# A change to a kernel

A Trainium2 kernel in raw Bass. Each change is traced through the code before it is run; then its result is given, and at the end why.

## The inputs

From the reference program:

~~~python
kernel_name = 'mk_sandwich_d1_jaxref_r8_802bb1'
~~~

The reference program's inputs, by name, type and shape:

~~~text
L0_attn_x: float32 [16, 512, 128]
L0_attn_in_proj_w: float32 [128, 512]
L0_attn_conv_w: float32 [256, 4]
L0_attn_conv_b: float32 [256]
L0_attn_x_proj_w: float32 [256, 40]
L0_attn_dt_proj_w: float32 [8, 256]
L0_attn_dt_proj_b: float32 [256]
L0_attn_A_log: float32 [256, 16]
L0_attn_D_param: float32 [256]
L0_attn_out_proj_w: float32 [256, 128]
L0_ffn_wqkv: float32 [2, 128, 1536]
L0_ffn_q_scale: float32 [2, 64]
L0_ffn_k_scale: float32 [2, 64]
L0_ffn_wo: float32 [2, 512, 128]
L0_ffn_ln_g: float32 [2, 128]
L0_ffn_ln_b: float32 [2, 128]
L0_ffn_w1: float32 [2, 128, 682]
L0_ffn_b1: float32 [2, 682]
L0_ffn_w2: float32 [2, 341, 128]
L0_ffn_b2: float32 [2, 128]
~~~

## The kernel

This version passes the check below. Parts that the changes do not touch are left out, as marked.

~~~python
from contextlib import ExitStack
import numpy as np
import concourse.bass as bass
from concourse import mybir
F32 = mybir.dt.float32
BF16 = mybir.dt.bfloat16
I32 = mybir.dt.int32
ALU = mybir.AluOpType
ACT = mybir.ActivationFunctionType
AX = mybir.AxisListType.X
B, T, D = 16, 512, 128
P = 128
# ... lines 13 to 18 stand in the diff
HID = 341
HCH = [(0, 128), (128, 128), (256, HID - 256)]
EPS = 1e-5
NEG = -1.0e30
# ... lines 23 to 42 stand in the diff
        self.sem, self.per, self.step = sem, per, step
    def __call__(self, b, i=0):
        return self.sem, (b * self.per + i + 1) * self.step
class Engine:
    def __init__(self, e):
        self.e, self.seen, self.table = e, {}, None
    def wait_ge(self, sem, value):
        if self.seen.get(sem.num, 0) < value:
            self.seen[sem.num] = value
            self.e.wait_ge(sem, value)
    def use_table(self, name):
        if self.table != name:
            self.table = name
            self.e.preload_act_table_set(name)
def weave(word, **streams):
    for part in word.split():
# ... lines 59 to 63 left out
def build(nc, a, out):
    with ExitStack() as ctx:
        def sb(name, shape, dt=F32):
            return ctx.enter_context(nc.sbuf_tensor(name, shape, dt))
        def sig(name, per, step=1):
            return Signal(ctx.enter_context(nc.semaphore(name)), per, step)
        mb = [ctx.enter_context(nc.psum_tensor(f"f_bank{n}", [P, T], F32)) for n in range(4)]
        lb = [ctx.enter_context(nc.psum_tensor(f"b_bank{n}", [P, T], F32)) for n in range(4)]
# ... lines 72 to 87 stand in the diff
        wo = sb("wo", [P, DEPTH, NC, D])
        ln_g = sb("ln_g", [P, DEPTH])
        ln_b = sb("ln_b", [P, DEPTH])
        w1 = sb("w1", [P, DEPTH, 2 * HID])
# ... lines 92 to 111 stand in the diff
            def __init__(self, n, banks, qr, kr, q_t, sq, m1, m2):
                self.banks = banks
                self.h_t = sb(f"h_t{n}", [P, T])
                self.sq, self.m1, self.m2, self.qr, self.kr, self.q_t = sq, m1, m2, qr, kr, q_t
                self.ss = sb(f"ss{n}", [P, 2, NT, HEADS])
                self.rn = sb(f"rn{n}", [P, 2, NT, HEADS])
                self.rn_t = sb(f"rn_t{n}", [P, 2, NT, HEADS])
                self.rq8 = sb(f"rq8{n}", [P, NT, HEADS])
                self.v = sb(f"v{n}", [P, NT, HEADS, DH + 1])
                self.vs = sb(f"vs{n}", [P, NT, HEADS, DH + 1])
                self.k_t = sb(f"k_t{n}", [P, NC, WIN + T])
                self.mx = sb(f"mx{n}", [P, HEADS, NT])
# ... lines 124 to 130 stand in the diff
                self.squared, self.summed = s("squared", 8), s("summed", 8)
                self.v_copied = s("v_copied", 4)
                self.rotated, self.added, self.last_added = s("rotated", 8), s("added", 7), s("last_added", 1)
                self.k_norm_step, self.q_norm_step = s("k_norm_step", 12), s("q_norm_step", 13)
                self.k_normed = s("k_normed", 4)
                self.qk_turned, self.qk_copied = s("qk_turned", 8), s("qk_copied", 8)
                self.v_shifted = [s("v_shifted_up", 1, 16), s("v_shifted_down", 1, 16)]
                self.scored, self.peaked, self.biased = s("scored", 8), s("peaked", 8), s("biased", 8)
                self.weighed, self.p_turned = s("weighed", 8), s("p_turned", 8)
                self.p_copied, self.p_copied_act = s("p_copied", 6), s("p_copied_act", 2)
                self.valued, self.inverted, self.o_done = s("valued", 8), s("inverted", 8), s("o_done", 8)
                self.o_turned, self.o_copied = s("o_turned", 4), s("o_copied", 4)
                self.wo_done, self.x_added = s("wo_done", 1), s("x_added", 1)
            def p_ready(self, b, hd):
                if hd % 4 == 3:
                    return self.p_copied_act(b, hd // 4)
                return self.p_copied(b, hd - hd // 4)
        class Norm:
            def __init__(self, n, per):
# ... lines 150 to 153 left out
                self.stats = sig(f"stats{n}", per)
                self.aggregated = sig(f"aggregated{n}", per)
# ... lines 156 to 163 stand in the diff
        nf, nb_, ne = Norm("_front", 2), Norm("_back", 3), Norm("_enter", 1)
        rot = big["kr1"][:, 0:2, :].rearrange("p c (a t d) -> p (c a) t d", a=2, t=NT)
        q_flat = big["q_t1"][:, :, :].rearrange("p c n -> p (c n)")
        n_pad = NCONV - 1 + T
# ... lines 168 to 184 stand in the diff
        e_turned, e_copied = sig("e_turned", 1), sig("e_copied", 1)
# ... lines 186 to 200 stand in the diff
        f_shifted, f_left, f_right = sig("f_shifted", 2), sig("f_left", 2), sig("f_right", 2)
        f_normed, f_turned, f_copied = sig("f_normed", 2), sig("f_turned", 2), sig("f_copied", 2)
# ... lines 203 to 205 left out
        w_loaded, tables_loaded = sig("w_loaded", 1, 16), sig("tables_loaded", 1, 16)
        a_exp, tables_made = sig("a_exp", 1), sig("tables_made", 1)
        first_loads = [
            (ident[:, :], a["c_ident"]),
# ... lines 210 to 224 stand in the diff
            (w1[:, :, :], a["L0_ffn_w1"].rearrange("l p n -> p l n")),
# ... lines 226 to 230 left out
        for l in range(DEPTH):
            more_loads.append((wo[:, l, :, :], a["L0_ffn_wo"][l, :, :].rearrange("(c p) n -> p c n", p=P)))
            for c, (c0, n) in enumerate(HCH):
                more_loads.append((w2[0:n, l, c, :], a["L0_ffn_w2"][l, c0:c0 + n, :]))
# ... lines 235 to 247 stand in the diff
                op = e.bn_stats(w.stat[:, t, :], src(t))
            op.then_inc(w.stats.sem, 1)
        def dve_norm_scale(E, e, w, b, i):
# ... lines 251 to 255 left out
            e.tensor_scalar(w.ve[:, :], w.mv[:, :, 1], EPS, None, ALU.add).then_inc(w.eps_added.sem, 1)
# ... lines 257 to 264 left out
        def pe_turn(e, bank, src):
# ... lines 266 to 276 stand in the diff
            dve_norm_stats(e, ne, b, 0, lambda t: x_in[:, t, :])
# ... lines 278 to 280 left out
            if b > 1:
                E.wait_ge(*wb.x_added(b - 2))
# ... lines 283 to 286 left out
            for h in range(NH2):
                E.wait_ge(*tap_made(b, h))
                for k in range(NCONV - 1):
                    if k:
                        E.wait_ge(*conv_step(b, 3 * h + k - 1))
# ... lines 292 to 313 stand in the diff
                E.wait_ge(*dt_log(b, h))
                E.wait_ge(*dt_clipped(b, h))
                e.tensor_tensor(dt[:, h, :], dt[:, h, :], dt_abs[:, h, :], ALU.add).then_inc(dt_made.sem, 1)
# ... lines 317 to 325 stand in the diff
            yield
            E.wait_ge(*e_copied(b))
            for i, bank in enumerate((B1, B0, B1, B0)):
                if i > 1:
                    E.wait_ge(*tap_made(b, i - 2))
                e.matmul(bank[:, :], w_in[:, i * P:(i + 1) * P], xn_t, start=True,
                         stop=True).then_inc(in_projected.sem, 1)
# ... lines 333 to 349 stand in the diff
            yield
            for h, bank in enumerate((B1, B0)):
# ... lines 352 to 354 left out
                e.activation(cv[:, h, :], bank[:, :], ACT.Identity, bias=conv_b[:, h:h + 1],
# ... lines 356 to 363 stand in the diff
            for h in range(NH2):
                E.wait_ge(*conv_step(b, 3 * h + 2))
# ... lines 366 to 378 stand in the diff
                e.activation(dt_abs[:, h, :], bank[:, :], ACT.Abs, bias=dt_b[:, h:h + 1]).then_inc(dt_size.sem, 1)
                yield
            E.use_table(EXP_LN)
            for h in range(NH2):
                E.wait_ge(*dt_size(b, h))
                e.activation(dt_abs[:, h, :], dt_abs[:, h, :], ACT.Exp, scale=-1.0).then_inc(dt_exp.sem, 1)
            for h in range(NH2):
                E.wait_ge(*dt_exp(b, h))
# ... lines 387 to 484 stand in the diff
            yield
            dve_norm_scale(E, e, nf, b, 1)
# ... lines 487 to 489 left out
            dve_normalise(E, e, nf, b, 1, lambda t: x2_next[:, t, :],
                          lambda t: x1_next[:, t, :]).then_inc(x2_made.sem, 1)
# ... lines 492 to 512 stand in the diff
            E.wait_ge(*y_normed(b))
# ... lines 514 to 516 left out
            e.tensor_tensor(x1_next[:, :, :], m_ln[:, :, :], x_in[:, :, :], ALU.add).then_inc(x1_made.sem, 1)
# ... lines 518 to 523 left out
        RING = (1, 2, 3, 1, 2, 3, 1, 2)
        TURNED_IN = (0, 0, 0, 0, 1, 2, 0, 3)
        def pe_attention(E, e, b, w, l, x):
            L0, L1, L2, L3 = w.banks
            def project(t, part):
                if part == 2:
                    i, bank = (2, 5, 7, 9)[t], L0
# ... lines 531 to 534 left out
                else:
                    k = t if part else 4 + t
                    bank = w.banks[RING[k]]
                    if k > 2:
                        E.wait_ge(*w.rotated(b, k - 3))
# ... lines 540 to 546 stand in the diff
                elif t < 3:
# ... lines 548 to 554 left out
                elif n == 6:
# ... lines 556 to 562 stand in the diff
            E.wait_ge(*w.h_copied(b))
            if w is wb and b < B - 1:
                E.wait_ge(*du_made(b + 1, 1))
# ... lines 566 to 578 left out
            for i in range(HEADS + 2):
                if i < HEADS:
                    hd, bank = i, (L0, L1)[i % 2]
# ... lines 582 to 629 left out
        def act_attention(E, e, b, w, l):
            L0, L1, L2, L3 = w.banks
# ... lines 632 to 634 left out
            e.activation(w.h_t[DH:, 1:T], L0[DH:, 0:T - 1], ACT.Copy).then_inc(w.h_copied.sem, 1)
            yield
            if w is wb and b < B - 1:
                E.wait_ge(*du_made(b + 1, 1))
            def square(k):
# ... lines 640 to 642 left out
                e.activation(w.sq[:, k % 2, :], w.banks[RING[k]][:, :], ACT.Square).then_inc(w.squared.sem, 1)
            def value(t):
                E.wait_ge(*w.projected(b, (2, 5, 7, 9)[t]))
                e.activation(w.v[:, t, :, 0:DH], heads(L0[:, :]), ACT.Copy).then_inc(w.v_copied.sem, 1)
            def channel_major(n):
# ... lines 648 to 653 stand in the diff
                             (value, 2), (square, 5), (value, 3), (square, 6), (channel_major, 0), (channel_major, 1),
# ... lines 655 to 660 left out
            for i in range(HEADS + 1):
                if i < HEADS:
                    hd, bank = i, (L0, L1)[i % 2]
# ... lines 664 to 682 left out
        def dve_attention(E, e, b, w, l, x):
# ... lines 684 to 714 left out
            def rotate(t, part, norms=()):
                k = t if part else 4 + t
                bank = w.banks[RING[k]]
                E.wait_ge(*w.squared(b, k))
                e.tensor_reduce(w.ss[:, part, t, :], heads(w.sq[:, t % 2, :]), AX, ALU.add).then_inc(w.summed.sem, 1)
# ... lines 720 to 728 left out
                e.tensor_tensor(halves(w.m2[:, t % 2, :]), halves(bank[:, :])[:, :, ::-1, :], table[1],
                                ALU.mult).then_inc(w.rotated.sem, 1)
# ... lines 731 to 738 stand in the diff
            for t in range(NT):
                yield from rotate(t, 1)
# ... lines 741 to 747 left out
            for i in range(HEADS + 2):
                if i < HEADS:
                    hd, bank = i, (L0, L1)[i % 2]
# ... lines 751 to 766 left out
                if i > 1:
                    hd = i - 2
                    E.wait_ge(*w.valued(b, hd))
                    e.reciprocal(w.rd[:, hd, :], ot[:, :, DH]).then_inc(w.inverted.sem, 1)
                    yield
                    E.wait_ge(*w.inverted(b, hd))
                    e.tensor_tensor(w.o[:, :, hd * DH:(hd + 1) * DH], ot[:, :, 0:DH],
                                    w.rd[:, hd, :].unsqueeze(2).to_broadcast([P, NT, DH]),
                                    ALU.mult).then_inc(w.o_done.sem, 1)
                    yield
            E.wait_ge(*w.wo_done(b))
            e.tensor_tensor(x[:, :, :], x[:, :, :], tm(L3), ALU.add).then_inc(w.x_added.sem, 1)
            yield
        def pool_attention(E, e, b, w):
# ... lines 781 to 787 stand in the diff
                E.wait_ge(*w.added(b, t))
                e.tensor_tensor(heads(w.kr[:, t, :]), heads(w.kr[:, t, :]),
                                w.rn[:, 1, t, :].unsqueeze(2).to_broadcast([P, HEADS, DH]),
                                ALU.mult).then_inc(w.k_normed.sem, 1)
# ... lines 792 to 805 left out
        def sp_attention(E, e, b, w):
            E.wait_ge(*w.v_copied(b, 3))
            e.dma_start(w.vs[0:WIN, 1:NT, :, :], w.v[WIN:, 0:NT - 1, :, :]).then_inc(w.v_shifted[0].sem, 16)
            yield
            e.dma_start(w.vs[WIN:, :, :, :], w.v[0:WIN, :, :, :]).then_inc(w.v_shifted[1].sem, 16)
            yield
        def pe_feed_forward(E, e, b, l):
# ... lines 813 to 816 left out
            e.matmul(sh[:, 1:, :], shift[:, 1, :], xa[:, 0:NT - 1, DH:], start=False, stop=True,
                     skip_group_check=True).then_inc(f_shifted.sem, 1)
# ... lines 819 to 823 left out
            for c, (c0, n) in enumerate(HCH):
# ... lines 825 to 833 left out
                e.matmul(L0[0:n, :], w1[:, l, c0:c0 + n], h2_t, start=True, stop=True).then_inc(a_projected.sem, 1)
                yield
# ... lines 836 to 844 stand in the diff
            L0, L1 = lb[0], lb[1]
            sh = L0[:, 0:NT * DH].rearrange("p (t d) -> p t d", t=NT)
# ... lines 847 to 849 left out
            e.activation(h2[:, :, DH:], sh, ACT.Copy).then_inc(f_right.sem, 1)
            yield
            E.wait_ge(*f_turned(b, l))
            e.activation(h2_t, L1[:, :], ACT.Identity, bias=ln_b[:, l:l + 1],
                         scale=ln_g[:, l:l + 1]).then_inc(f_copied.sem, 1)
# ... lines 855 to 939 left out
        def sp_first(E, e):
            for dst, src in first_loads:
                e.dma_start(dst, src, allow_slow_non_contiguous=True).then_inc(w_loaded.sem, 16)
        def sp_tables(E, e):
            for dst, src in more_loads:
                e.dma_start(dst, src, allow_slow_non_contiguous=True).then_inc(tables_loaded.sem, 16)
        def dve_first(E, e):
            e.memset(half[:, :], -0.5)
            for w in (wf, wb):
                e.memset(w.h_t[DH:, 0:1], 0.0)
# ... lines 950 to 973 stand in the diff
            def body(e):
                E = Engine(e)
                for k in range(-2, B):
# ... lines 977 to 979 left out
                    weave(ORDER[name],
                          B=(back if k >= 0 else none)(E, e, k),
# ... lines 982 to 984 left out
        with nc.Block() as block:
            block.sync(lambda e: sp_first(Engine(e), e))
# ... lines 987 to 1000 stand in the diff
        with nc.Block() as block:
# ... lines 1002 to 1010 left out
def constants():
    f = np.float32
    c = {"c_ident": np.eye(P, dtype=f)}
    sh = np.zeros((2, P, P), f)
# ... lines 1015 to 1021 stand in the diff
    m = np.zeros((P, NT, P), bool)
# ... lines 1023 to 1049 left out
~~~

## The check

Each version is built for the chip and then run in the instruction-level simulator with its race detector on. The run must end, and the outputs must be finite and agree with the reference within bounds. A version can fail by a data race, a semaphore race, a deadlock, NaN or inf, wrong values, a read of memory that it has not written, or a refusal by the build. The simulator fills memory that was never written with NaN and refuses most reads of bytes that still belong to an earlier tile. The race detector takes semaphore waits and drains, with what follows from them, as order. Queue order serves between TensorE's matmuls and transposes, except in the row-tile case below; on another engine it does not order a compute instruction's write after an earlier compute instruction's read, whatever the distance. It also counts as data races, when nothing orders them, two engines on one PSUM bank and 32-partition quadrant, reads included; two matmuls from different row tiles of one tiling mode into one bank and quadrant; and two Pool instructions in which different Q7 cores both read or both write the same 16 partitions, the cores being counted from each operand's start partition. A wait on an engine's compute instruction covers its earlier compute instructions. Most reads of SBUF or PSUM bytes last written under another tensor's name are refused, padding included.

## Change 1, to the kernel above

~~~diff
--- before.py
+++ after.py
@@ -13,6 +13,7 @@
 NT = T // P
 DI, NH2 = 256, 2
 NS, NCONV, RANK = 16, 4, 8
+NG, NSCAN, SLOTS = DI // 16, 32, 3
 DEPTH, HEADS, DH, WIN = 2, 8, 64, 64
 INNER = HEADS * DH
 NC = INNER // P
@@ -23,20 +24,11 @@
 MAGIC = 0x5F3759DF
 EXP_LN, GELU, SILU = "natural_log_exp_and_others", "gelu_and_others", "silu_and_others"
 ORDER = {
-    "pe": (
-        "F3 B1 F9 B1 F1 B1 F3 B1 F1 B1 F8 B2 F1 B1 F5 B1 F6 B1 F2 B1 F1 B1 F9 B1 F2 B1 F2 B1 F3 B1 F5 B2 F1 B1 F1 "
-        "B1 F1 B1 F1 B4 F1 B1 F1 B1 F1 B1 F1 B1 F2 B1 F2 B1 F2 B1 F2 B4 F1 B4 F2 B6 F1 B5 F3 B2 F2 B1 F1 B2 F1 B2 "
-        "F2 B1 F3 B1 E1 F2 E2 F4 B1 E1 F1 B1 F1 E1 F4 E1 B1 F4 E2 F1 B4 F2 B1 F3"),
-    "act": (
-        "F7 B2 F6 B2 F7 B1 F1 B1 F9 B1 F2 B1 F1 B1 F8 B1 F3 B3 F4 B10 F2 B1 F2 B2 F2 B1 F1 B1 F4 B1 F1 B2 F2 B3 "
-        "F2 B2 F1 B1 F2 B1 F3 B1 F1 B3 F2 E1 B1 F1 E4 F2 B1 F1 E1 F2 E1 F1 B1 E2 B1 E1 B1 E1 F4"),
-    "dve": (
-        "B2 F7 B1 F2 B1 F2 B1 F14 B1 F2 B1 F4 B1 F4 B1 F10 B1 F2 B1 F2 B1 F2 B1 F2 B1 F2 B1 F2 B1 F2 B1 F2 B1 F3 "
-        "B1 F1 B2 F1 B11 F2 B4 F1 B4 F2 B2 F1 E1 B7 F1 B1 F2 B1 F1 B1 F1 B1 F1 B1 F2 B1 F1 B1 F1 B1 F2 B1 F1 B2 "
-        "F1 B1 F3 B1 F3 B1 F3 B2 F1 B1 F2 B1 F2 B2 F2 B7 F2 E1 B5 F1 B7 F1 B2 F2 B3 F2 B1 F1 B1 F5 B1 F2 B1 F11 "
-        "B1 E1 F2 B1 F3 B1 F2 B1 F3 B1 F1 E1 F3 E4 F2 E1 F11 E2 F2 E1 B1 E1 F1 B1 F1 B1 E1 B5 F1"),
-    "pool": "F3 B1 F20 B1 F6 B1 F1 B1 F4 B2 F2 B2 F1 B4 F11 E1 B1 E1 B1 E3",
-    "sp": "E1 B1 F2 B2",
+    "pe": "B1 F1 E1",
+    "act": "B1 F1 E1",
+    "dve": "B1 F1 E1",
+    "pool": "B1 F1 E1",
+    "sp": "B1 F1 E1",
 }
 class Signal:
     def __init__(self, sem, per, step=1):
@@ -72,16 +64,16 @@
         ident = sb("ident", [P, P])
         identb = sb("identb", [P, P], BF16)
         shift = sb("shift", [P, 2, P])
-        selb = sb("selb", [96, 2 * NS], BF16)
+        sel = sb("sel", [P, 2, 32])
         maskb = sb("maskb", [P, NT * P], BF16)
         half = sb("half", [P, NT])
         w_in = sb("w_in", [P, 2 * DI])
         conv_w = sb("conv_w", [P, NH2, NCONV])
         conv_b = sb("conv_b", [P, NH2])
         w_x = sb("w_x", [P, NH2, RANK + 2 * NS])
-        w_dt = sb("w_dt", [2 * NS + RANK, DI])
+        w_dt = sb("w_dt", [P, DI])
         dt_b = sb("dt_b", [P, NH2])
-        a_neg = sb("a_neg", [P, NH2, NS])
+        a_neg = sb("a_neg", [P, NSCAN])
         d_par = sb("d_par", [P, NH2])
         w_out = sb("w_out", [P, NH2, D])
         wqkv = sb("wqkv", [P, DEPTH, 3 * INNER])
@@ -92,20 +84,16 @@
         b1 = sb("b1", [P, DEPTH, 6])
         w2 = sb("w2", [P, DEPTH, 3, D])
         tab = sb("tab", [P, DEPTH, 4, NT, DH])
-        scl = sb("scl", [P, DEPTH, 4, DH])
         x_in = sb("x_in", [P, NT, D])
-        u = sb("u", [P, NH2, T])
-        zs = sb("zs", [P, NH2, T])
-        bc3 = sb("bc3", [96, T], BF16)
-        dt = sb("dt", [P, NH2, T])
-        du = sb("du", [P, NH2, T])
-        da = sb("da", [P, 2, NH2, T])
-        dbu = sb("dbu", [P, NH2, T])
-        hs = sb("hs", [P, 2, NH2, T])
-        cs = sb("cs", [P, 2, T])
-        gy = sb("gy", [P, 2, NH2, T])
-        m_ln = gy[:, 0, 0, :].rearrange("p (t d) -> p t d", t=NT)
-        yg = hs[:, 0, :, :]
+        u_both = sb("u", [P, 2, NH2, T])
+        zs_both = sb("zs", [P, 2, NH2, T])
+        spread = sb("spread", [P, SLOTS, 2, T])
+        scl = spread[:, 0, 0, :].rearrange("p (l q d) -> p l q d", l=DEPTH, q=4)
+        c_all = sb("c_all", [P, 2, T])
+        da = sb("da", [P, 4, T])
+        hs = sb("hs", [P, 4, T])
+        gy = sb("gy", [P, 8, T])
+        m_ln = gy[:, 0, :].rearrange("p (t d) -> p t d", t=NT)
         x1_next = sb("x1_next", [P, NT, D])
         x2_next = sb("x2_next", [P, NT, D])
         class Attention:
@@ -124,7 +112,7 @@
                 self.nb = sb(f"nb{n}", [P, HEADS, NT])
                 self.rd = sb(f"rd{n}", [P, HEADS, NT])
                 self.pr = m1[:, :, :].rearrange("p b (t k) -> p b t k", t=NT)
-                self.p_t, self.o, self.o_t = m2, qr, q_t
+                self.p_t, self.o, self.o_t = m2, kr, q_t
                 s = lambda name, per, step=1: sig(f"{name}{n}", per, step)
                 self.x_turned, self.h_copied = s("x_turned", 1), s("h_copied", 1)
                 self.projected = s("projected", 12)
@@ -156,8 +144,8 @@
                 self.eps_added = sig(f"eps_added{n}", per)
                 self.scaled = sig(f"scaled{n}", per)
         flat2 = lambda x: x[:, :, :, :].rearrange("p a b n -> p (a b) n")
-        wf = Attention(0, mb, qr=flat2(da), kr=flat2(hs), q_t=flat2(gy), sq=dbu, m1=cs, m2=sb("m20", [P, 2, T]))
-        big = {n: sb(n, [P, NC, T]) for n in ("qr1", "kr1", "q_t1")}
+        wf = Attention(0, mb, qr=da, kr=hs, q_t=gy[:, 0:4, :], sq=gy[:, 4:6, :], m1=gy[:, 6:8, :], m2=c_all)
+        big = {n: sb(n, [P, c, T]) for n, c in (("qr1", 2), ("kr1", NC), ("q_t1", NC))}
         mid = {n: sb(n, [P, 2, T]) for n in ("sq1", "m11", "m21")}
         wb = Attention(1, lb, qr=big["qr1"], kr=big["kr1"], q_t=big["q_t1"], sq=mid["sq1"], m1=mid["m11"],
                        m2=mid["m21"])
@@ -168,17 +156,17 @@
         x_pad = q_flat[:, 0:NH2 * n_pad].rearrange("p (h n) -> p h n", h=NH2)
         e_xn = q_flat[:, NH2 * n_pad:NH2 * n_pad + T].rearrange("p (t d) -> p t d", t=NT)
         xn_t = big["qr1"][:, 1, :]
-        bc_r1 = big["qr1"][0:32, 2, :]
-        dt_r = big["qr1"][0:2 * NS + RANK, 3, :]
-        bc_mid = mid["sq1"][0:32, 0, 0:T // 2].bitcast(BF16)
+        dt_r = q_flat[0:RANK, NH2 * n_pad:NH2 * n_pad + T]
         cv, dt_abs = mid["m11"], mid["m21"]
-        a_log = big["kr1"][:, 2:4, 0:NS]
+        dt, du = wb.k_t[:, 0:2, WIN:], wb.k_t[:, 2:4, WIN:]
+        mask_f = big["kr1"][:, 3, :]
+        a_log = big["kr1"][:, 2, 0:NSCAN]
         x_cur = sb("x_cur", [P, NT, D])
         xa = sb("xa", [P, NT, D])
         h2 = sb("h2", [P, NT, D])
         h2_t = big["qr1"][:, 0, :]
         ge = big["kr1"][:, 0:2, :]
-        ff = sb("ff", [P, 3, T])
+        ff = wb.vs[:, 1:, :, :].rearrange("p t h d -> p (t h d)")[:, 0:3 * T].rearrange("p (c n) -> p c n", c=3)
         o_buf = h2
         x_loaded = sig("x_loaded", 1, 16)
         pad_zeroed, e_normed = sig("pad_zeroed", 1), sig("e_normed", 1)
@@ -186,15 +174,20 @@
         in_projected = sig("in_projected", 4)
         tap_made, conv_step = sig("tap_made", 2), sig("conv_step", 6)
         z_made, u_made = sig("z_made", 2), sig("u_made", 2)
-        x_projected, bc_high, dt_taken = sig("x_projected", 1), sig("bc_high", 1), sig("dt_taken", 1)
-        bc_rest, bc_middle, bc_low, bc_mid_copied = (sig("bc_rest", 1), sig("bc_middle", 1), sig("bc_low", 1),
-                                                     sig("bc_mid_copied", 1))
+        x_projected, dt_taken = sig("x_projected", 1), sig("dt_taken", 1)
         dt_projected, dt_size, dt_clipped = sig("dt_projected", 2), sig("dt_size", 2), sig("dt_clipped", 2)
         dt_exp, dt_log = sig("dt_exp", 2), sig("dt_log", 2)
         dt_made, du_made = sig("dt_made", 2), sig("du_made", 2)
-        b_spread, c_spread, c_copied = sig("b_spread", NS), sig("c_spread", NS), sig("c_copied", NS)
-        decayed, fed, scanned = sig("decayed", 2 * NS), sig("fed", 2 * NS), sig("scanned", 2 * NS)
-        read_out, summed_up = sig("read_out", 2 * NS), sig("summed_up", 2 * NS)
+        dt_stored, du_stored = sig("dt_stored", 1, 16), sig("du_stored", 1, 16)
+        slot_loaded = [sig(f"slot_loaded{n}", 1, 16) for n in range(SLOTS)]
+        b_spread, c_spread, c_copied = sig("b_spread", 2), sig("c_spread", 2), sig("c_copied", 2)
+        decayed, fed, scanned = sig("decayed", NSCAN), sig("fed", NSCAN), sig("scanned", NSCAN)
+        read_out, summed_up = sig("read_out", NSCAN), sig("summed_up", NSCAN // 4)
+        def loaded(b, g):
+            n = b * NG + g
+            return slot_loaded[n % SLOTS](n // SLOTS)
+        def slot(b, g):
+            return (b * NG + g) % SLOTS
         skipped, gated, out_projected = sig("skipped", 2), sig("gated", 2), sig("out_projected", 1)
         y_normed, x1_made, x2_made = sig("y_normed", 1), sig("x1_made", 1), sig("x2_made", 1)
         x2_copied, x1_copied = sig("x2_copied", 1), sig("x1_copied", 1)
@@ -210,15 +203,17 @@
             (w_in[:, :], a["L0_attn_in_proj_w"]),
             (w_x[:, :, 0:2 * NS], a["L0_attn_x_proj_w"][:, RANK:].rearrange("(h p) n -> p h n", p=P)),
             (w_x[:, :, 2 * NS:], a["L0_attn_x_proj_w"][:, 0:RANK].rearrange("(h p) n -> p h n", p=P)),
-            (w_dt[2 * NS:, :], a["L0_attn_dt_proj_w"]),
+            (w_dt[0:RANK, :], a["L0_attn_dt_proj_w"]),
             (conv_w[:, :, :], a["L0_attn_conv_w"].rearrange("(h p) k -> p h k", p=P)),
             (conv_b[:, :], a["L0_attn_conv_b"].rearrange("(h p) -> p h", p=P)),
             (dt_b[:, :], a["L0_attn_dt_proj_b"].rearrange("(h p) -> p h", p=P)),
         ]
         more_loads = [
-            (cs[:, 0, :], a["c_mask"]),
-            (cs[0:96, 1, 0:2 * NS], a["c_sel"]),
-            (a_log[:, :, :], a["L0_attn_A_log"].rearrange("(h p) k -> p h k", p=P)),
+            (mask_f, a["c_mask"]),
+            (sel[:, :, :], a["c_sel"]),
+            *((a_log[n * 16:(n + 1) * 16, k::2][:, 8 * h + 4 * w:8 * h + 4 * w + 4],
+               a["L0_attn_A_log"][:, 8 * k + n:8 * k + n + 1].rearrange("(h j w e) n -> h w e (j n)", h=2, j=4, w=2)[h, w, :, :])
+              for n in range(8) for k in range(2) for h in range(NH2) for w in range(2)),
             (d_par[:, :], a["L0_attn_D_param"].rearrange("(h p) -> p h", p=P)),
             (w_out[:, :, :], a["L0_attn_out_proj_w"].rearrange("(h p) n -> p h n", p=P)),
             (wqkv[:, :, :], a["L0_ffn_wqkv"].rearrange("l p n -> p l n")),
@@ -235,13 +230,15 @@
                 for g in range(2):
                     src = a["L0_ffn_b1"][l:l + 1, g * HID + c0:g * HID + c0 + n]
                     more_loads.append((b1[0:n, l, 3 * g + c:3 * g + c + 1], src.rearrange("a p -> p a")))
-            more_loads.append((w2[n:n + 1, l, 2, :], a["L0_ffn_b2"][l:l + 1, :]))
+            more_loads.append((w2[96:97, l, 2, :], a["L0_ffn_b2"][l:l + 1, :]))
             for q, name in ((0, "L0_ffn_q_scale"), (2, "L0_ffn_k_scale")):
                 src = a[name][l:l + 1, :]
                 hd = DH // 2
                 for dst, piece in ((scl[:, l, q, :], src), (scl[:, l, q + 1, 0:hd], src[:, hd:DH]),
                                    (scl[:, l, q + 1, hd:DH], src[:, 0:hd])):
                     more_loads.append((dst, piece.to_broadcast([P, piece.shape[1]])))
+        steps = nc.dram_tensor("steps", (2, DI, 2, T), F32, kind="Internal").ap()
+        b_all, dbu, y_sum, b_out = mb[0:2], mb[2], mb[3], mb[0]
         tm = lambda bank: bank[:, :].rearrange("p (t d) -> p t d", t=NT)
         def dve_norm_stats(e, w, b, i, src):
             for t in range(NT):
@@ -266,11 +263,23 @@
             for n in range(4):
                 op = e.transpose(bank[:, n * P:(n + 1) * P], src(n), ident[:, :])
             return op
+        def group_rows(b, g):
+            h, w, j = g // 8, g // 4 % 2, g % 4
+            c0 = h * P + j * 32 + w * 16
+            return steps[b % 2, c0:c0 + 16, :, :].rearrange("e k t -> e (k t)").unsqueeze(0).to_broadcast([8, 16, 2 * T])
         def sp_enter(E, e, b):
             if b > 0:
                 E.wait_ge(*x1_made(b - 1))
             e.dma_start(x_in[:, :, :], a["L0_attn_x"][b:b + 1, :, :].rearrange(
                 "b (t p) d -> p (b t) d", p=P)).then_inc(x_loaded.sem, 16)
+            yield
+        def sp_spill(E, e, b):
+            for h in range(NH2):
+                E.wait_ge(*dt_made(b, h))
+            e.dma_start(steps[b % 2, :, 0, :].rearrange("(h p) t -> p h t", p=P), dt[:, :, :]).then_inc(dt_stored.sem, 16)
+            yield
+            E.wait_ge(*du_made(b, 1))
+            e.dma_start(steps[b % 2, :, 1, :].rearrange("(h p) t -> p h t", p=P), du[:, :, :]).then_inc(du_stored.sem, 16)
             yield
         def dve_enter(E, e, b):
             E.wait_ge(*x_loaded(b))
@@ -292,22 +301,15 @@
                     e.scalar_tensor_tensor(cv[:, h, :], x_pad[:, h, k:k + T], conv_w[:, h, k:k + 1], cv[:, h, :],
                                            ALU.mult, ALU.add).then_inc(conv_step.sem, 1)
                     yield
-            E.wait_ge(*bc_high(b))
-            E.wait_ge(*dt_taken(b))
-            e.tensor_tensor(bc_r1, lb[3][0:32, :], bc3[0:32, :], ALU.subtract).then_inc(bc_rest.sem, 1)
-            yield
-            E.wait_ge(*bc_rest(b))
-            e.tensor_copy(bc_mid, bc_r1).then_inc(bc_middle.sem, 1)
-            yield
-            E.wait_ge(*bc_middle(b))
-            e.tensor_tensor(bc3[64:96, :], bc_r1, bc_mid, ALU.subtract).then_inc(bc_low.sem, 1)
-            yield
             for h in range(NH2):
                 E.wait_ge(*dt_size(b, h))
+                if b > 0:
+                    E.wait_ge(*dt_stored(b - 1))
                 e.tensor_scalar(dt[:, h, :], lb[2 + h][:, :], dt_b[:, h:h + 1], 0.0, ALU.add,
                                 ALU.max).then_inc(dt_clipped.sem, 1)
                 yield
         def pool_enter(E, e, b):
+            u, zs = u_both[:, b % 2, :, :], zs_both[:, b % 2, :, :]
             pool_norm(E, e, ne, b, 0)
             yield
             for h in range(NH2):
@@ -317,9 +319,12 @@
                 yield
                 E.wait_ge(*dt_made(b, h))
                 E.wait_ge(*u_made(b, h))
+                if b > 0:
+                    E.wait_ge(*du_stored(b - 1))
                 e.tensor_tensor(du[:, h, :], dt[:, h, :], u[:, h, :], ALU.mult).then_inc(du_made.sem, 1)
                 yield
         def pe_enter(E, e, b):
+            u, zs = u_both[:, b % 2, :, :], zs_both[:, b % 2, :, :]
             B0, B1 = lb[2], lb[3]
             E.wait_ge(*e_normed(b))
             pe_turn(e, B0, lambda n: e_xn[:, n, :]).then_inc(e_turned.sem, 1)
@@ -333,17 +338,16 @@
                 yield
             E.wait_ge(*u_made(b, 1))
             for h in range(NH2):
-                op = e.matmul(B1[0:2 * NS + RANK, :], w_x[:, h, :], u[:, h, :], start=h == 0, stop=h == 1)
+                op = e.matmul(B1[0:RANK, :], w_x[:, h, 2 * NS:], u[:, h, :], start=h == 0, stop=h == 1)
             op.then_inc(x_projected.sem, 1)
             yield
             E.wait_ge(*dt_taken(b))
             for h, bank in enumerate((B0, B1)):
-                if h:
-                    E.wait_ge(*bc_rest(b))
-                e.matmul(bank[:, :], w_dt[32:40, h * P:(h + 1) * P], dt_r[32:40, :], start=True,
+                e.matmul(bank[:, :], w_dt[0:RANK, h * P:(h + 1) * P], dt_r, start=True,
                          stop=True).then_inc(dt_projected.sem, 1)
                 yield
         def act_enter(E, e, b):
+            u, zs = u_both[:, b % 2, :, :], zs_both[:, b % 2, :, :]
             B0, B1 = lb[2], lb[3]
             E.wait_ge(*e_turned(b))
             e.activation(xn_t, B0[:, :], ACT.Copy).then_inc(e_copied.sem, 1)
@@ -356,8 +360,8 @@
                              scale=conv_w[:, h, NCONV - 1:NCONV]).then_inc(tap_made.sem, 1)
                 yield
             E.use_table(SILU)
-            if b > 0:
-                E.wait_ge(*x1_made(b - 1))
+            if b > 1:
+                E.wait_ge(*x1_made(b - 2))
             for h, bank in enumerate((B1, B0)):
                 E.wait_ge(*in_projected(b, 2 + h))
                 e.activation(zs[:, h, :], bank[:, :], ACT.Silu).then_inc(z_made.sem, 1)
@@ -366,13 +370,7 @@
                 e.activation(u[:, h, :], cv[:, h, :], ACT.Silu).then_inc(u_made.sem, 1)
             yield
             E.wait_ge(*x_projected(b))
-            if b > 0:
-                E.wait_ge(*summed_up(b - 1, 2 * NS - 1))
-            e.activation(bc3[0:32, :], B1[0:32, :], ACT.Copy).then_inc(bc_high.sem, 1)
-            e.activation(dt_r[32:40, :], B1[32:40, :], ACT.Copy).then_inc(dt_taken.sem, 1)
-            yield
-            E.wait_ge(*bc_rest(b))
-            e.activation(bc3[32:64, :], bc_r1, ACT.Copy).then_inc(bc_mid_copied.sem, 1)
+            e.activation(dt_r, B1[0:RANK, :], ACT.Copy).then_inc(dt_taken.sem, 1)
             yield
             for h, bank in enumerate((B0, B1)):
                 E.wait_ge(*dt_projected(b, h))
@@ -387,98 +385,99 @@
                 e.activation(dt_abs[:, h, :], dt_abs[:, h, :], ACT.Ln, bias=1.0).then_inc(dt_log.sem, 1)
             yield
         def pe_front(E, e, b):
-            B0, B1, B2, B3 = mb
-            acc = (B0, B1)
-            E.wait_ge(*du_made(b, 1))
-            E.wait_ge(*bc_low(b))
-            E.wait_ge(*bc_mid_copied(b))
+            u, zs = u_both[:, b % 2, :, :], zs_both[:, b % 2, :, :]
+            E.wait_ge(*u_made(b, 1))
             if b > 0:
                 E.wait_ge(*wf.x_added(b - 1))
             else:
                 E.wait_ge(*tables_made(0))
-            def add_states(n):
+            for k, (bank, done) in enumerate(zip(mb, (b_spread, b_spread, c_spread, c_spread))):
                 for h in range(NH2):
-                    E.wait_ge(*read_out(b, 2 * n + h))
-                    e.matmul(acc[h][:, :], ident[:, :], gy[:, n % 2, h, :], start=n == 0,
-                             stop=n == NS - 1).then_inc(summed_up.sem, 1)
-                    yield
-            for n in range(NS):
-                if n:
-                    E.wait_ge(*fed(b, 2 * n - 1))
-                e.matmul(B2[:, :], selb[:, n:n + 1].to_broadcast([96, P]), bc3[:, :], start=True,
-                         stop=True).then_inc(b_spread.sem, 1)
-                yield
-                if n:
-                    E.wait_ge(*c_copied(b, n - 1))
-                e.matmul(B3[:, :], selb[:, NS + n:NS + n + 1].to_broadcast([96, P]), bc3[:, :], start=True,
-                         stop=True).then_inc(c_spread.sem, 1)
-                yield
-                if n:
-                    yield from add_states(n - 1)
-            yield from add_states(NS - 1)
+                    op = e.matmul(bank[:, :], w_x[:, h, 8 * k:8 * k + 8].unsqueeze(2).to_broadcast([P, 8, 16]),
+                                  u[:, h, :], start=h == 0, stop=h == 1)
+                op.then_inc(done.sem, 1)
+                yield
+            for m in range(NSCAN // 4):
+                h, w, j0 = m // 4, m // 2 % 2, 2 * (m % 2)
+                if m == 0:
+                    E.wait_ge(*c_copied(b, 1))
+                elif m == 4:
+                    E.wait_ge(*skipped(b, 0))
+                E.wait_ge(*read_out(b, 4 * m + 3))
+                for k in range(2):
+                    for j in range(2):
+                        op = e.matmul(y_sum[32 * (j0 + j):32 * (j0 + j) + 32, :], sel[:, w, :],
+                                      gy[:, (4 * m + 2 * j + k) % 8, :], start=w == 0 and k == 0, stop=w == 1 and k == 1,
+                                      skip_group_check=True)
+                op.then_inc(summed_up.sem, 1)
+                yield
             E.wait_ge(*gated(b, 1))
             for t in range(NT):
                 for h in range(NH2):
-                    op = e.matmul(B2[:, t * P:(t + 1) * P], yg[:, h, t * P:(t + 1) * P], w_out[:, h, :], start=h == 0,
-                                  stop=h == 1)
+                    op = e.matmul(b_out[:, t * P:(t + 1) * P], u[:, h, t * P:(t + 1) * P], w_out[:, h, :],
+                                  start=h == 0, stop=h == 1)
             op.then_inc(out_projected.sem, 1)
             yield
             E.wait_ge(*x2_made(b))
             yield from pe_attention(E, e, b, wf, 0, x2_next)
         def act_front(E, e, b):
-            E.wait_ge(*du_made(b, 1))
             if b > 0:
                 E.wait_ge(*wf.x_added(b - 1))
             else:
                 E.wait_ge(*tables_made(0))
-            for n in range(NS):
-                j = n % 2
-                for h in range(NH2):
-                    if n > 1:
-                        E.wait_ge(*scanned(b, 2 * n - 4 + h))
-                    E.use_table(EXP_LN)
-                    e.activation(da[:, j, h, :], dt[:, h, :], ACT.Exp,
-                                 scale=a_neg[:, h, n:n + 1]).then_inc(decayed.sem, 1)
-                    yield
-                E.wait_ge(*c_spread(b, n))
-                if n > 1:
-                    E.wait_ge(*read_out(b, 2 * n - 3))
-                e.activation(cs[:, j, :], mb[3][:, :], ACT.Copy).then_inc(c_copied.sem, 1)
+            def decay(s):
+                E.wait_ge(*loaded(b, s // 2))
+                if s > 3:
+                    E.wait_ge(*scanned(b, s - 4))
+                E.use_table(EXP_LN)
+                e.activation(da[:, s % 4, :], spread[:, slot(b, s // 2), 0, :], ACT.Exp,
+                             scale=a_neg[:, s:s + 1]).then_inc(decayed.sem, 1)
+            decay(0)
+            yield
+            for k, bank in enumerate((dbu, y_sum)):
+                E.wait_ge(*c_spread(b, k))
+                e.activation(c_all[:, k, :], bank[:, :], ACT.Copy).then_inc(c_copied.sem, 1)
+                yield
+            for s in range(1, NSCAN):
+                decay(s)
                 yield
             yield from act_attention(E, e, b, wf, 0)
         def dve_front(E, e, b):
-            B0, B1, B2, B3 = mb
-            acc = (B0, B1)
-            E.wait_ge(*du_made(b, 1))
+            u, zs = u_both[:, b % 2, :, :], zs_both[:, b % 2, :, :]
             if b > 0:
                 E.wait_ge(*wf.x_added(b - 1))
-            for n in range(NS):
-                j = n % 2
-                for h in range(NH2):
-                    E.wait_ge(*b_spread(b, n))
-                    if n:
-                        E.wait_ge(*scanned(b, 2 * n - 2 + h))
-                    e.tensor_tensor(dbu[:, h, :], du[:, h, :], B2[:, :], ALU.mult).then_inc(fed.sem, 1)
-                    yield
-                    E.wait_ge(*fed(b, 2 * n + h))
-                    E.wait_ge(*decayed(b, 2 * n + h))
-                    if n > 1:
-                        E.wait_ge(*read_out(b, 2 * n - 4 + h))
-                    e.tensor_tensor_scan(hs[:, j, h, :], da[:, j, h, :], dbu[:, h, :], 0.0, ALU.mult,
-                                         ALU.add).then_inc(scanned.sem, 1)
-                    yield
-            for h in range(NH2):
-                E.wait_ge(*summed_up(b, 2 * NS - 2 + h))
-                e.scalar_tensor_tensor(yg[:, h, :], u[:, h, :], d_par[:, h:h + 1], acc[h][:, :], ALU.mult,
+            def skip(h):
+                E.wait_ge(*summed_up(b, 4 * h + 3))
+                e.scalar_tensor_tensor(u[:, h, :], u[:, h, :], d_par[:, h:h + 1], y_sum[:, :], ALU.mult,
                                        ALU.add).then_inc(skipped.sem, 1)
-                yield
+            E.wait_ge(*c_copied(b, 0))
+            for s in range(NSCAN):
+                E.wait_ge(*b_spread(b, s % 2))
+                E.wait_ge(*loaded(b, s // 2))
+                if s:
+                    E.wait_ge(*scanned(b, s - 1))
+                e.tensor_tensor(dbu[:, :], spread[:, slot(b, s // 2), 1, :], b_all[s % 2][:, :],
+                                ALU.mult).then_inc(fed.sem, 1)
+                yield
+                E.wait_ge(*fed(b, s))
+                E.wait_ge(*decayed(b, s))
+                if s > 3:
+                    E.wait_ge(*read_out(b, s - 4))
+                e.tensor_tensor_scan(hs[:, s % 4, :], da[:, s % 4, :], dbu[:, :], 0.0, ALU.mult,
+                                     ALU.add).then_inc(scanned.sem, 1)
+                yield
+                if s == 20:
+                    skip(0)
+                    yield
+            skip(1)
+            yield
             E.wait_ge(*out_projected(b))
-            dve_norm_stats(e, nf, b, 0, lambda t: B2[:, t * P:(t + 1) * P])
+            dve_norm_stats(e, nf, b, 0, lambda t: b_out[:, t * P:(t + 1) * P])
             yield
             dve_norm_scale(E, e, nf, b, 0)
             yield
             dve_normalise(E, e, nf, b, 0, lambda t: m_ln[:, t, :],
-                          lambda t: B2[:, t * P:(t + 1) * P]).then_inc(y_normed.sem, 1)
+                          lambda t: b_out[:, t * P:(t + 1) * P]).then_inc(y_normed.sem, 1)
             yield
             E.wait_ge(*x1_made(b))
             dve_norm_stats(e, nf, b, 1, lambda t: x1_next[:, t, :])
@@ -492,21 +491,20 @@
             yield
             yield from dve_attention(E, e, b, wf, 0, x2_next)
         def pool_front(E, e, b):
-            for n in range(NS):
-                j = n % 2
-                for h in range(NH2):
-                    E.wait_ge(*scanned(b, 2 * n + h))
-                    E.wait_ge(*c_copied(b, n))
-                    if n > 1:
-                        E.wait_ge(*summed_up(b, 2 * n - 4 + h))
-                    elif b > 0:
-                        E.wait_ge(*wf.x_added(b - 1))
-                    e.tensor_tensor(gy[:, j, h, :], hs[:, j, h, :], cs[:, j, :], ALU.mult).then_inc(read_out.sem, 1)
-                    yield
+            u, zs = u_both[:, b % 2, :, :], zs_both[:, b % 2, :, :]
+            for s in range(NSCAN):
+                E.wait_ge(*c_copied(b, s % 2))
+                E.wait_ge(*scanned(b, s))
+                if s > 7:
+                    E.wait_ge(*summed_up(b, s // 4 - 2))
+                elif b > 0:
+                    E.wait_ge(*wf.x_added(b - 1))
+                e.tensor_tensor(gy[:, s % 8, :], hs[:, s % 4, :], c_all[:, s % 2, :], ALU.mult).then_inc(read_out.sem, 1)
+                yield
             for h in range(NH2):
                 E.wait_ge(*skipped(b, h))
                 E.wait_ge(*z_made(b, h))
-                e.tensor_tensor(yg[:, h, :], yg[:, h, :], zs[:, h, :], ALU.mult).then_inc(gated.sem, 1)
+                e.tensor_tensor(u[:, h, :], u[:, h, :], zs[:, h, :], ALU.mult).then_inc(gated.sem, 1)
                 yield
             pool_norm(E, e, nf, b, 0)
             yield
@@ -540,7 +538,6 @@
                 e.matmul(bank[:, :], w.h_t[:, t * P:(t + 1) * P], wqkv[:, l, part * INNER:(part + 1) * INNER],
                          start=True, stop=True).then_inc(w.projected.sem, 1)
             def turn(t, part):
-                src = w.kr if part else w.qr
                 n = 2 * t + part
                 if part:
                     E.wait_ge(*w.k_normed(b, t))
@@ -556,7 +553,7 @@
                     E.wait_ge(*w.qk_copied(b, 3))
                 else:
                     E.wait_ge(*w.rotated(b, (0, 0, 0, 0, 6, 7, 0, 5)[n]))
-                pe_turn(e, w.banks[TURNED_IN[n]], lambda c: src[:, t, c * P:(c + 1) * P]).then_inc(
+                pe_turn(e, w.banks[TURNED_IN[n]], lambda c: (w.kr[:, t, c * P:(c + 1) * P] if part else w.qr[:, t % 2, c * P:(c + 1) * P])).then_inc(
                     w.qk_turned.sem, 1)
             pe_turn(e, L0, lambda n: x[:, n, :]).then_inc(w.x_turned.sem, 1)
             yield
@@ -648,6 +645,9 @@
                 t, part = n // 2, n % 2
                 dst, off = (w.k_t, WIN) if part else (w.q_t, 0)
                 E.wait_ge(*w.qk_turned(b, n))
+                if n == 1 and w is wb and b < B - 1:
+                    E.wait_ge(*dt_stored(b + 1))
+                    E.wait_ge(*du_stored(b + 1))
                 e.activation(dst[:, :, off + t * P:off + (t + 1) * P], w.banks[TURNED_IN[n]][:, :].rearrange(
                     "p (c n) -> p c n", c=NC), ACT.Copy).then_inc(w.qk_copied.sem, 1)
             for piece, n in ((square, 0), (square, 1), (value, 0), (square, 2), (square, 3), (value, 1), (square, 4),
@@ -731,8 +731,9 @@
                 yield
                 yield from some(norms, 2)
                 if k == 7:
+                    E.wait_ge(*w.qk_turned(b, 2))
                     E.wait_ge(*w.rotated(b, 7))
-                    e.tensor_tensor(w.qr[:, t, :], w.m1[:, t % 2, :], w.m2[:, t % 2, :],
+                    e.tensor_tensor(w.qr[:, t % 2, :], w.m1[:, t % 2, :], w.m2[:, t % 2, :],
                                     ALU.add).then_inc(w.last_added.sem, 1)
                     yield
             k_norms, q_norms = inverse_norms(1, w.k_norm_step), inverse_norms(0, w.q_norm_step)
@@ -781,7 +782,9 @@
             def add(t, part):
                 k = t if part else 4 + t
                 E.wait_ge(*w.rotated(b, k))
-                e.tensor_tensor((w.qr, w.kr)[part][:, t, :], w.m1[:, t % 2, :], w.m2[:, t % 2, :],
+                if part == 0 and t > 1:
+                    E.wait_ge(*w.qk_turned(b, 2 * t - 4))
+                e.tensor_tensor(w.kr[:, t, :] if part else w.qr[:, t % 2, :], w.m1[:, t % 2, :], w.m2[:, t % 2, :],
                                 ALU.add).then_inc(w.added.sem, 1)
             def normalise_key(t):
                 E.wait_ge(*w.k_norm_step(b, 11))
@@ -836,9 +839,9 @@
             E.wait_ge(*f_gated(b, 3 * l + 2))
             for t in range(NT):
                 for c, (c0, n) in enumerate(HCH):
-                    k = n + (c == 2)
-                    op = e.matmul(L0[:, t * P:(t + 1) * P], ff[0:k, c, t * P:(t + 1) * P], w2[0:k, l, c, :],
-                                  start=c == 0, stop=c == 2)
+                    e.matmul(L0[:, t * P:(t + 1) * P], ff[0:n, c, t * P:(t + 1) * P], w2[0:n, l, c, :], start=c == 0,
+                             stop=False)
+                op = e.matmul(L0[:, t * P:(t + 1) * P], w_dt[96:97, 0:P], w2[96:97, l, 2, :], start=False, stop=True)
             op.then_inc(f_out.sem, 1)
             yield
         def act_feed_forward(E, e, b, l):
@@ -950,24 +953,22 @@
                 e.memset(w.k_t[:, :, 0:WIN], 0.0)
                 e.memset(w.v[:, :, :, :], 1.0)
                 e.memset(w.vs[0:WIN, 0, :, :], 0.0)
-            E.wait_ge(*w_loaded(len(first_loads) - 1))
-            e.memset(ff[:, 2, :], 1.0)
+            e.memset(w_dt[96:, :], 1.0)
         def dve_tables(E, e):
             E.wait_ge(*tables_loaded(len(more_loads) - 1))
             e.tensor_copy(identb[:, :], ident[:, :])
-            e.tensor_copy(maskb[:, :], cs[:, 0, :])
-            e.tensor_copy(selb[:, :], cs[0:96, 1, 0:2 * NS])
+            e.tensor_copy(maskb[:, :], mask_f)
             for l in range(DEPTH):
                 for q in range(4):
                     e.tensor_tensor(tab[:, l, q, :, :], rot[:, q, :, :],
                                     scl[:, l, q:q + 1, :].to_broadcast([P, NT, DH]), ALU.mult)
             E.wait_ge(*a_exp(0))
-            e.tensor_scalar(a_neg[:, :, :], a_neg[:, :, :], -1.0, None, ALU.mult).then_inc(tables_made.sem, 1)
+            e.tensor_scalar(a_neg[:, :], a_neg[:, :], -1.0, None, ALU.mult).then_inc(tables_made.sem, 1)
             yield
         def act_tables(E, e):
             E.wait_ge(*tables_loaded(len(more_loads) - 1))
             E.use_table(EXP_LN)
-            e.activation(a_neg[:, :, :], a_log[:, :, :], ACT.Exp).then_inc(a_exp.sem, 1)
+            e.activation(a_neg[:, :], a_log, ACT.Exp).then_inc(a_exp.sem, 1)
             yield
         def program(name, enter, front, back, tables=None):
             none = lambda *_: iter(())
@@ -987,14 +988,25 @@
             block.vector(lambda e: dve_first(Engine(e), e))
         nc.all_engine_barrier()
         def sp_front(E, e, b):
-            return sp_attention(E, e, b, wf)
+            if b == 0:
+                E.wait_ge(*tables_made(0))
+            E.wait_ge(*dt_stored(b))
+            E.wait_ge(*du_stored(b))
+            for g in range(NG):
+                n = b * NG + g - SLOTS
+                if n >= 0:
+                    E.wait_ge(*scanned(n // NG, 2 * (n % NG) + 1))
+                e.dma_start(spread[:, slot(b, g), :, :], group_rows(b, g)).then_inc(loaded(b, g)[0], 16)
+                yield
+            yield from sp_attention(E, e, b, wf)
         def sp_all(e):
             E = Engine(e)
             for k in range(-2, B):
                 weave(ORDER["sp"],
                       B=sp_back(E, e, k) if k >= 0 else iter(()),
                       F=sp_front(E, e, k + 1) if 0 <= k + 1 < B else iter(()),
-                      E=sp_enter(E, e, k + 2) if k + 2 < B else iter(()))
+                      E=sp_enter(E, e, k + 2) if k + 2 < B else iter(()),
+                      S=sp_spill(E, e, k + 2) if k + 2 < B else iter(()))
                 if k == -2:
                     sp_tables(E, e)
             E.wait_ge(*stored(B - 1))
@@ -1015,7 +1027,11 @@
     sh[0, np.arange(P - 1), np.arange(1, P)] = 1
     sh[1, P - 1, 0] = 1
     c["c_shift"] = sh
-    c["c_sel"] = np.tile(np.eye(2 * NS, dtype=f), (3, 1))
+    sel = np.zeros((8, 16, 2, 2, 16), f)
+    for w in range(2):
+        for r in range(16):
+            sel[:, r, w, w, r] = 1
+    c["c_sel"] = sel.reshape(P, 2, 32)
     q, k = np.arange(P)[:, None], np.arange(P)[None, :]
     i = q % WIN
     bad = (i + WIN < k) | (i + WIN > k + WIN)
~~~

### Trace

1. Hunks in diff order.
 - Constants: NG=16, NSCAN=32, SLOTS=3.
 - `ORDER` becomes `"B1 F1 E1"` for all five engines.
 - Buffers: `sel`, `spread`, `c_all` and 4/8-deep `da`/`hs`/`gy` are new. `dt`/`du` move into `wb.k_t`, `ff` into `wb.vs`, `o` onto `kr`, and `qr` becomes two deep.
 - Semaphores: `dt_stored`, `du_stored`, three `slot_loaded`; scan counts change.
 - Loads: `a_log` by pieces, `c_sel`, b2 into row 96 of `w2`.
 - DRAM `steps`, `sp_spill`, `group_rows`; enter streams wait on stores.
 - The PE/ACT/DVE/Pool fronts become 32 scans, with banks mb[0..3].
 - Attention: `qr` indexed `t % 2`; new waits on `qk_turned`, `dt_stored`, `du_stored`.
 - Feed-forward bias by a K=1 matmul at partition 96.
 - `dve_first` loses its `w_loaded` wait; tables are adapted.
 - `sp_front` loads 16 groups; `sp_all` gains stream S. `constants` builds the new selector.

2. Is the index algebra consistent? Scan s=2g+k, with g=8h+4w+j. `group_rows` takes channels `h*P + j*32 + w*16`, 16 rows repeated 8 times, so partition 16n+e holds channel e of the group. The `a_log` slice `k::2`, then `8h+4w..+4`, puts state 8k+n there. The spread matmul gives row 16n+e the B (or C) row 8k+n. `sel[:, w, :]` sums over n into column 16w+e, and the output starts at 32(j0+j), so the output row is j*32+w*16+e. At m=5: h=1, w=0, j0=2, scans 20 to 23, g=10 and 11, that is 8+2 and 8+3. The algebra closes.

3. Do two open accumulation groups in `y_sum` clear each other? Each output covers exactly one 32-partition quadrant, and `start` is set only for w=0, k=0. The Trainium skill's PSUM page says `first_mm` clears the bank on the written quadrants alone. Quadrants 0 and 1 are opened at m=0, 2 and 3 at m=1, and all are closed at m=2 and 3. At m=4, `skipped(b, 0)` is waited for before bank 3 restarts. This closes.

4. Is `gy` reused safely? Pool at s=8 waits `summed_up(b, 0)`, which covers scans 0 to 3 and so slot 0. At s=31 it waits `summed_up(b, 5)`, scans 20 to 23, slot 7. `hs` at s=4 waits `read_out(b, 0)`, and `da` at s=4 waits `scanned(b, 0)`. For `spread`, g=3 waits `scanned(0, 1)`, the last scan of group 0. That covers the DVE reads, and the ACT read through `decayed`. The ring is sound.

5. Do `dt` and `du` inside `wb.k_t` collide with keys? `channel_major(1)` waits `dt_stored(b + 1)` and `du_stored(b + 1)` before the first key write, and `dve_enter` waits `wb.x_added(b - 2)` before the batch is normalised. Columns 0:WIN stay zero. `ff` uses slices 1 to 3 of `vs`, 1560 elements against the 1536 needed, and leaves the zeroed slice 0 alone. This closes on the printed lines.

6. Is the bias matmul legal? `w_dt[96:97, 0:P]` and `w2[96:97, ...]` both start at partition 96, a permitted tile start. HCH[2] has n=85, so row 96 is free. Row 96 of `w_dt` is set by `e.memset(w_dt[96:, :], 1.0)`. The other matmuls of that group use the 128-row mode, so they are not different row tiles of one mode. It closes.

7. Who now waits for the first loads? The removed line `E.wait_ge(*w_loaded(len(first_loads) - 1))` was the only printed wait on that semaphore, and the following barrier passed it on to every engine. `ident` is then read by PE after `e_normed(0)`, which rests on `x_loaded(0)`, a later DMA of the same issuing engine. The DMA page of the Trainium skill says completion is not FIFO per issuing engine, but that a strongly ordered increment follows earlier writes of its own SDMA engine. The x load spans 128 partitions, hence 16 engines. On the chip the loads probably have landed; whether the detector accepts that is open. This is a real possible race.

8. Now the stream order. The body of `weave` is left out, but the old SP word `"E1 B1 F2 B2"` gives F exactly the two yields of `sp_attention` and E the single yield of `sp_enter`. A count is therefore a number of generator advances, in the word's order.

9. Step k=-2 on SP: B and F are empty, and E runs `sp_enter(0)` without a wait. S then spills dt and du of batch 0 after `dt_made` and `du_made`. If S is drained after the word, this step completes, and `sp_tables` is issued.

10. Step k=-1 on SP: B is empty. `F1` advances `sp_front(0)` to its first yield: it waits for the tables and both stores, and issues group 0 only. `E1` then advances `sp_enter(1)`, whose first instruction is the unchanged `E.wait_ge(*x1_made(b - 1))`, that is `x1_made(0)`. Groups 1 to 15 stand behind that wait in SP's queue.

11. Can `x1_made(0)` arrive with only group 0 loaded? Pool makes it after `y_normed(0)`, which needs `out_projected(0)`, `gated(0, 1)`, `skipped(0, 1)` and `summed_up(0, 7)`. The last needs `read_out(0, 31)`, hence scan 31, hence `loaded(0, 15)`. At s=2, DVE waits `loaded(0, 1)`, whose DMA SP has not issued. The cycle is closed on SP and DVE.

12. Does DVE block independently? Its word is also `"B1 F1 E1"`. In step -1, `F1` runs `fed(0, 0)`. `E1` then enters `dve_enter(1)` with `E.wait_ge(*x_loaded(b))`, which needs the `sp_enter(1)` DMA behind `x1_made(0)`, which needs all of DVE's 32 scans. A second cycle exists on DVE alone. The old DVE word had its first E part deep in the front's advances, and the old SP front had no work needed before x1. Repeating the word instead of draining it would not help, because the block lies in the first pass.

13. Forecast. The arithmetic, ring and bank use trace clean. Two faults remain. The lost `w_loaded` wait is met earlier, and it is a race if the later load's completion is not credited as order. The `"B1 F1 E1"` order puts waits for batch 0's finished scan ahead of the loads and scans that finish it, on every schedule. A hang is the forecast, with a data race as the alternative.

Verdict before the run: it deadlocks (chance of passing: 4 in 100).

### Result

The version was refused by the build.

~~~text
AssertionError: matmul: the stationary operand (lhsT) lowers to [[80, 128], [1, 8], [0, 16]], which must be a [K, M] pattern with exactly one free dimension (got 3 dims including the partition dim); slice or rearrange lhsT so its free dims merge (the compiler back end: "RHS AP can only have one free dimension")
  line 1018, in build: block.tensor(program("pe", pe_enter, pe_front, pe_back))
  line 981, in body: weave(ORDER[name],
  line 52, in weave: next(streams[part[0]], None)
  line 396, in pe_front: op = e.matmul(bank[:, :], w_x[:, h, 8 * k:8 * k + 8].unsqueeze(2).to_broadcast([P, 8, 16]),
~~~

## Trying a fix

The message names the `lhsT` of `pe_front`: `w_x[:, h, 8 * k:8 * k + 8].unsqueeze(2).to_broadcast([P, 8, 16])` has row step 80 and free dims [1, 8] and [0, 16]. They cannot merge: eight columns step by 1, each repeated sixteen times by step 0. The change's new spread matmuls bring this. The repair needs 2 x 4 x 128 materialised columns. A new 4 KiB tensor would strain SBUF, but `gy[:, 6:8, :]` holds exactly that and is idle from `wf.x_added(b - 1)` until Pool's scan 6, which follows `c_copied(b, 1)`. DVE fills it behind a new signal. Two traced faults would follow and are mended too: step 7's removed `w_loaded` wait, and steps 10 to 12's `B1 F1 E1`, where enter waits precede the front that satisfies them.

~~~diff
--- before.py
+++ after.py
@@ -25,9 +25,9 @@
 EXP_LN, GELU, SILU = "natural_log_exp_and_others", "gelu_and_others", "silu_and_others"
 ORDER = {
-    "pe": "B1 F1 E1",
-    "act": "B1 F1 E1",
-    "dve": "B1 F1 E1",
-    "pool": "B1 F1 E1",
-    "sp": "B1 F1 E1",
+    "pe": "B999 F999 E999",
+    "act": "B999 F999 E999",
+    "dve": "B999 F999 E999",
+    "pool": "B999 F999 E999",
+    "sp": "B999 F999 E999 S999",
 }
 class Signal:
@@ -180,4 +180,5 @@
         dt_made, du_made = sig("dt_made", 2), sig("du_made", 2)
         dt_stored, du_stored = sig("dt_stored", 1, 16), sig("du_stored", 1, 16)
+        w_repeated = sig("w_repeated", 1)
         slot_loaded = [sig(f"slot_loaded{n}", 1, 16) for n in range(SLOTS)]
         b_spread, c_spread, c_copied = sig("b_spread", 2), sig("c_spread", 2), sig("c_copied", 2)
@@ -392,7 +393,8 @@
             else:
                 E.wait_ge(*tables_made(0))
+            E.wait_ge(*w_repeated(b))
             for k, (bank, done) in enumerate(zip(mb, (b_spread, b_spread, c_spread, c_spread))):
                 for h in range(NH2):
-                    op = e.matmul(bank[:, :], w_x[:, h, 8 * k:8 * k + 8].unsqueeze(2).to_broadcast([P, 8, 16]),
+                    op = e.matmul(bank[:, :], gy[:, 6 + h, k * P:(k + 1) * P],
                                   u[:, h, :], start=h == 0, stop=h == 1)
                 op.then_inc(done.sem, 1)
@@ -447,4 +449,8 @@
             if b > 0:
                 E.wait_ge(*wf.x_added(b - 1))
+            for h in range(NH2):
+                op = e.tensor_copy(gy[:, 6 + h, :].rearrange("p (n r) -> p n r", r=16),
+                                   w_x[:, h, 0:2 * NS].unsqueeze(2).to_broadcast([P, 2 * NS, 16]))
+            op.then_inc(w_repeated.sem, 1)
             def skip(h):
                 E.wait_ge(*summed_up(b, 4 * h + 3))
@@ -954,4 +960,5 @@
                 e.memset(w.v[:, :, :, :], 1.0)
                 e.memset(w.vs[0:WIN, 0, :, :], 0.0)
+            E.wait_ge(*w_loaded(len(first_loads) - 1))
             e.memset(w_dt[96:, :], 1.0)
         def dve_tables(E, e):
~~~

Each stationary operand becomes 128 contiguous columns, so the refusal should go. Column 16n+r still carries state 8k+n. The new signal orders the copies before PE, and `c_copied` orders PE's reads before Pool reuses the slots. Draining B, F, E and then S follows the dependencies between batches. The risks are left-out waits that relied on the old interleaving, the shape of the `group_rows` DMA, and the SBUF and semaphore totals; together they leave the odds near even. Chance of passing: 45 in 100.

The patched version passed the check.

The run confirms that the patched version builds and passes, though it was not run on a chip. It cures the refusal. The order words and the restored wait were not tested alone; of the "Two traced faults", step 7 left the race "open". The long words run B, F and E one after another within each engine; the interleaving that change 1 removed from the words does not come back. A copy made once in `dve_tables` would also serve, if its 4 KiB fit.

## Why change 1 failed

Two free dimensions with counts above 1 merge only when the outer step equals the inner step times the inner count. For the refused operand that product is 0 × 16 = 0 and the outer step is 1. The rule of one free dimension comes from the build's message. The original kernel also broadcast a stationary operand, `selb[:, n:n + 1].to_broadcast([96, P])`; its slice one column wide protected it, leaving a single free dimension of step 0.

On a chip. The build refuses this version, so no program exists and nothing reaches a chip.

The trace in hindsight. Step 2 is true as far as it goes, but it left the gap. It used the spread matmul only for its meaning, "gives row 16n+e the B (or C) row 8k+n". Step 6 asked whether the bias matmul was legal; no step asked that of the new `to_broadcast([P, 8, 16])` operand. Setting its steps and counts beside the removed `selb` operand would have shown a new form.

Steps 10 to 12 found waits that block each other under `"B1 F1 E1"`. That deadlock was not run, since the build stopped first. Step 13 is false where it says "Two faults remain": the refused operand was another, and it decided the result, so the forecast of a hang missed. The patched version does not have either cycle: each word lets F advance up to 999 times before E, enough on SP for the 16 group loads and on DVE for all 32 scans.

Step 7's lost `w_loaded` wait is back in `dve_first`. Whether its absence would have been reported as a race was not run.

To carry over. When a change hands a matmul a sliced, rearranged or broadcast stationary operand, write out its step and count pairs and check that the free dimensions merge into one. A broadcast of a single column does; a repeat of each of several columns does not.
